# A change to a kernel

A Trainium2 kernel in raw Bass. Each change is traced through the code before it is run; then its result is given, and at the end why.

## The kernel

This version passes the check below. Parts that the changes do not touch are left out, as marked.

~~~python
from contextlib import ExitStack
import numpy as np
import concourse.bass as bass
from concourse import mybir
F32 = mybir.dt.float32
F32R = mybir.dt.float32r
BF16 = mybir.dt.bfloat16
I32 = mybir.dt.int32
ALU = mybir.AluOpType
ACT = mybir.ActivationFunctionType
AX = mybir.AxisListType
P = 128
B, T, D = 8, 256, 128
CTX = 256
PAIRS = B // 2
TT = T // P
NT = 2 * TT
N = 2 * T
EPS = 1e-5
EPS_OUT = 1e-6
GH = 4
# ... lines 22 to 24 left out
H3, D3 = 8, 16
NE = 8
# ... lines 27 to 35 left out
class Attn:
    def __init__(self, name, groups_of_batch, halves, scale, srow):
        self.name, self.gpb, self.halves, self.scale, self.srow = name, groups_of_batch, halves, scale, srow
        self.groups = 2 * groups_of_batch
        self.items = GH * halves
        self.keys = 2 * P * halves
A0 = Attn("L0", H0 // GH, 1, float(D0) ** -0.5, D0)
# ... lines 43 to 72 stand in the diff
         ("nullv", H0 // 2 * P), ("wout0", H0 // 2 * D), ("sel0", H0 // 2 * P), ("wcT", D),
         ("a1", D), ("a2", D)]
LATE = [("wr", D), ("wk", D), ("wv", D), ("mu", 2), ("win", D), ("gres", 1),
        ("wq2", 4 * P), ("wk2", 4 * P), ("perm2", 4 * P), ("wv2", D), ("wp2", 2 * D), ("rt2", NE),
        ("bg2", NE * FT2), ("b12", NE * FT2), ("gb", 9), ("b2e", D), ("etri", NE * NE),
        ("wq3", 4 * P), ("wk3", 2 * 4 * P), ("bq3", 4), ("bk3", 4), ("msel", 4), ("wv3", 2 * D),
        ("wox3", D), ("wo3", 2 * D), ("rt3", NE), ("fw1", E3 * F3), ("fb1", E3 * FT3),
# ... lines 80 to 83 left out
def signals():
# ... lines 85 to 92 left out
    for a in (A0, A2, A3):
        g, n = a.groups, a.name
        s.update({f"{n}proj": 2 * g, f"{n}score": 8 * g, f"{n}max": 8 * g, f"{n}mt": g, f"{n}mte": g,
                  f"{n}mrow": 16 * g, f"{n}st": a.items * g, f"{n}p": a.items * g,
                  f"{n}pv": a.halves * g})
    s.update(L0act=2 * 2 * A0.groups, L0qkr=2 * A0.groups, L0v=8, L0ve=8, L0o=A0.groups, L0oe=A0.groups,
             L0nul=2, L0pn=2, L0rr=2, L0r=8, L0rm=8, L0y=2, L0ys=2, L0yr=2, L0yx=2, L0init=1, xlb=1)
    s.update(f_a=1, f_r=1, f_k=1, f_rp=1, f_kp=1, f_th=1, f_kr=1, f_ka=1, f_v=1)
    s.update(L1w=1, L1y=1, L1fy=1, L1fb=1, L1ft=1)
    s.update(L2bp=2 * A2.groups, L2k=A2.groups, L2q=GH * A2.groups, L2v=1, L2ve=4, L2ext=1,
             L2init=1, L2xb=1)
    s.update(L3tm=2 * A3.groups, L3bp=2 * A3.groups,
             L3k=2 * A3.groups, L3q=GH * A3.groups, L3v=1, L3vt=1, L3ve=1, L3mask=1, L3xb=1)
    for n in ("L2", "L3"):
        s.update({f"{n}oe": 2, f"{n}tn": 2, f"{n}on": 2, f"{n}tb": 2, f"{n}ont": 2, f"{n}y": 2,
                  f"{n}yx": 2})
# ... lines 109 to 115 left out
def program(nc, t, steps):
# ... lines 117 to 119 left out
    with ExitStack() as ctx:
        def sb(name, shape, dt=F32, where=None):
            return (where or ctx).enter_context(nc.sbuf_tensor(name + "_sb", shape, dt))
        S = {n: ctx.enter_context(nc.semaphore(n + "_sem")) for n in sig}
# ... lines 124 to 127 left out
        xb = sb("xb", [P, NT, D])
        xn = sb("xn", [P, NT, D])
        xnT = sb("xnT", [P, N])
# ... lines 131 to 166 left out
        on = sb("on", [P, NT, P])
# ... lines 168 to 200 left out
        oe = hb[:, 0, :]
        ont = hb[:, 1, :].rearrange("p (n d) -> p n d", n=NT)
# ... lines 203 to 205 left out
        bank = [ctx.enter_context(nc.psum_tensor(f"bank{i}", [P, 512], F32)) for i in range(8)]
        SB_, TB, OB, PJ, PX = bank[0:2], bank[2:4], bank[4:6], bank[6], bank[7]
# ... lines 208 to 221 left out
        def four(ap):
            return ap.rearrange("p (n d) -> p n d", n=NT)
# ... lines 224 to 230 left out
        def _(sp):
# ... lines 232 to 245 left out
            with sp.Fori(0, PAIRS) as it:
# ... lines 247 to 249 left out
                def rows_of_maxima(a):
                    for u in range(a.groups):
                        sp.wait_ge(S[a.name + "mte"], at_cut(a.name + "mte", u + 1))
                        dst, src = stack_row(a, u)
                        sp.dma_start(dst, src).then_inc(S[a.name + "mrow"], 16)
# ... lines 255 to 271 left out
                sp.dma_start(t["out"][it].rearrange("p (n d) -> p n d", n=NT), xb[:, :, :]).then_inc(S["stored"], 16)
# ... lines 273 to 276 left out
        def _(pe):
            mm = nc.tensor.matmul
            ident = w["ident"]
# ... lines 280 to 293 left out
            with pe.Fori(0, PAIRS) as it:
                regs = turn(pe, it)
                def at(name, n=None):
                    return count(pe, regs, name, n)
# ... lines 298 to 336 left out
                def project0(u, q):
# ... lines 338 to 348 left out
                def project2(u, q):
# ... lines 350 to 353 left out
                    if q == 0:
                        m = mm(PJ[:, 0:T], w["wq2"][:, sl], xnT[:, b * T:(b + 1) * T], start=True, stop=True)
                    else:
                        mm(PJ[:, 0:T], w["perm2"][:, sl], ctxT[:, 0, b, :], start=True, stop=True)
                        m = mm(PJ[:, T:2 * T], w["wk2"][:, sl], xnT[:, b * T:(b + 1) * T],
                               start=True, stop=True, skip_group_check=True)
                    m.then_inc(S["L2proj"], 1)
                def project3(u, q):
                    b, s = u // A3.gpb, 2 * (u % A3.gpb) + q
# ... lines 363 to 365 left out
                    mm(PJ[:, 0:T], w["wq3"][:, s * P:(s + 1) * P], xnT[:, b * T:(b + 1) * T], start=True, stop=True)
                    for k in range(2):
                        m = mm(PJ[:, T:2 * T], w["wk3"][:, (k * 4 + s) * P:(k * 4 + s + 1) * P], ctxT[:, k, b, :],
                               start=(k == 0), stop=(k == 1), skip_group_check=True)
                    m.then_inc(S["L3proj"], 1)
                def scores(a, u, c):
                    for i in range(TT):
# ... lines 373 to 375 left out
                        dst = SB_[n % 2]
                        if a is A0:
# ... lines 378 to 380 left out
                            m = mm(dst[:, 0:T + 2], qkr0[rows, u % 2, c // 2, 0, i * P:(i + 1) * P],
                                   qkr0[rows, u % 2, c // 2, 1, :],
                                   start=True, stop=True)
                        elif a is A2:
# ... lines 385 to 387 left out
                            m = mm(dst[:, :], q2[0:MROW, u % RING, c, i * P:(i + 1) * P], k2[0:MROW, u % RING, :],
                                   start=True, stop=True)
                        else:
# ... lines 391 to 393 left out
                            m = mm(dst[:, 0:T], q3[0:MROW, u % RING, c, i * P:(i + 1) * P],
                                   k3[0:MROW, u % RING, c // 2, :], start=True, stop=True)
                        m.then_inc(S[a.name + "score"], 1)
                def turn_maxima(a, u):
# ... lines 398 to 405 stand in the diff
                    m.then_inc(S[a.name + "mt"], 1)
                def scores_T(a, u, h, c):
                    n = a.items * u + GH * h + c
# ... lines 409 to 412 left out
                    dst = TB[n % 2]
                    for j in range(2):
                        key = slice((2 * h + j) * P, (2 * h + j + 1) * P)
                        if a is A0:
                            k, q = qk0[0:D0 + 1, u % RING, c, 1, key], qk0[0:D0 + 1, u % RING, c, 0, 0:T]
                        elif a is A2:
# ... lines 419 to 421 left out
                        m = mm(dst[:, j * T:(j + 1) * T], k, q, start=(j == 0), stop=(j == 1), skip_group_check=True)
                    m.then_inc(S[a.name + "st"], 1)
                def values(a, u, h):
                    pe.wait_ge(S[a.name + "p"], at(a.name + "p", a.items * u + GH * (h + 1)))
                    b, g = u // a.gpb, u % a.gpb
                    buf = (a.halves * u + h) % 2
                    if a is A0:
                        if u:
                            pe.wait_ge(S["L0oe"], at("L0oe", u))
                        for q in range(2):
                            for j in range(2):
                                for c in range(2):
                                    head = GH * g + 2 * q + c
                                    m = mm(OB[0][64 * c:64 * c + 64, q * T:(q + 1) * T],
                                           v0[:, b, j, head * D0:(head + 1) * D0],
                                           pbuf[:, buf, 2 * q + c, j * T:(j + 1) * T],
                                           start=(j == 0), stop=(j == 1), skip_group_check=True)
# ... lines 439 to 441 left out
                        for j in range(2):
                            for c in range(GH):
                                m = mm(OB[1][32 * c:32 * c + 32, 0:T], w["esum"][:, g * 32:(g + 1) * 32],
                                       pbuf[:, buf, c, j * T:(j + 1) * T],
                                       start=(g == j == 0), stop=(g == a.gpb - 1 and j == 1), skip_group_check=True)
                        m.then_inc(S["L0pv"], 1)
                        return
                    if b and g == h == 0:
                        pe.wait_ge(S[a.name + "oe"], at(a.name + "oe", 1))
                    vv = v2 if a is A2 else v3
                    of_set = H2 // (2 * GH) if a is A2 else 1
                    s, first = g // of_set, g % of_set == 0
                    for j in range(2):
                        for c in range(GH):
                            m = mm(OB[0][32 * c:32 * c + 32, s * T:(s + 1) * T], vv[:, b, 2 * h + j, GH * g + c, :],
                                   pbuf[:, buf, c, j * T:(j + 1) * T], start=(first and h == j == 0),
                                   stop=(g % of_set == of_set - 1 and h == a.halves - 1 and j == 1),
                                   skip_group_check=True)
                    m.then_inc(S[a.name + "pv"], 1)
                def finish0(b):
                    pe.wait_ge(S["L0mte"], at("L0mte", A0.gpb * (b + 1) if b else A0.gpb + 1))
                    mm(PX[:, 0:T], wn0[:, :], xnT[:, b * T:(b + 1) * T], start=True, stop=False, skip_group_check=True)
                    for i in range(TT):
                        m = mm(PX[:, i * P:(i + 1) * P], nmS[:, b, i, :], ident[:, :], start=False, stop=(i == 1),
                               skip_group_check=True)
                    m.then_inc(S["L0nul"], 1)
                    pe.wait_ge(S["L0rr"], at("L0rr", b + 1))
                    for q in range(4):
                        dst = PX if q % 2 == 0 else OB[1]
                        if q >= 2:
                            pe.wait_ge(S["L0rm"], at("L0rm", 4 * b + q - 1))
                        for k in range(2):
                            m = mm(dst[:, k * T:(k + 1) * T], w["sel0"][:, (2 * q + k) * P:(2 * q + k + 1) * P],
                                   rr[:, :], start=(k == 0), stop=(k == 1), skip_group_check=True)
                        m.then_inc(S["L0r"], 1)
                    pe.wait_ge(S["L0rm"], at("L0rm", 4 * b + 4))
                    for i in range(TT):
                        for q in range(H0 // 2):
                            mm(PX[:, i * P:(i + 1) * P], oT0[:, q, i * P:(i + 1) * P], w["wout0"][:, q * D:(q + 1) * D],
                               start=(i == q == 0), stop=False, skip_group_check=True)
# ... lines 482 to 510 stand in the diff
                            project(u, n)
                        elif step == "scores":
                            scores(a, u, n)
                        elif step == "before":
                            before()
                        elif step == "turn":
                            turn_maxima(a, u)
                        elif step == "exp":
# ... lines 519 to 526 stand in the diff
                        for j in range(TT):
                            for f in range(2):
                                if n >= 2:
# ... lines 530 to 537 left out
                def values2():
                    for n in range(NT):
                        m = mm(TB[0][:, n * P:(n + 1) * P], xnT[:, n * P:(n + 1) * P], w["wv2"][:, :],
                               start=(n == 0), stop=True, skip_group_check=True)
# ... lines 542 to 544 left out
                def values3():
                    for n in range(NT):
                        for k in range(2):
                            m = mm(TB[0][:, n * P:(n + 1) * P], ctxT[:, k, n // TT, (n % TT) * P:(n % TT + 1) * P],
                                   w["wv3"][:, k * D:(k + 1) * D], start=(n == k == 0), stop=(k == 1),
                                   skip_group_check=True)
                    m.then_inc(S["L3v"], 1)
                    pe.wait_ge(S["L3ve"], at("L3ve"))
                def tokens_by(lhs, wgt, dst, name):
                    for n in range(NT):
                        m = mm(dst[:, n * P:(n + 1) * P], lhs[:, n * P:(n + 1) * P], wgt, start=(n == 0), stop=True,
                               skip_group_check=True)
                    m.then_inc(S[name], 1)
                def route(part, n, rt_):
                    pe.wait_ge(S["xT"], at("xT", part + 1))
                    for k in range(NT):
                        m = mm(PJ[:, k * NE:(k + 1) * NE], xnT[:, k * P:(k + 1) * P], rt_[:, :], start=(k == 0),
                               stop=True, skip_group_check=True)
                    m.then_inc(S[n + "lg"], 1)
                def gate_bias(n, b2):
                    pe.wait_ge(S[n + "gate"], at(n + "gate"))
                    for k in range(NT):
                        m = pe.transpose(PX[0:NE, k * P:(k + 1) * P], gates[:, k, :], ident[:, :])
                    m.then_inc(S[n + "gt"], 1)
                    pe.wait_ge(S[n + "gts"], at(n + "gts"))
                    for k in range(NT):
                        m = mm(PJ[:, k * P:(k + 1) * P], gT[:, k * P:(k + 1) * P], b2, start=(k == 0), stop=True,
                               skip_group_check=True)
                    m.then_inc(S[n + "bias"], 1)
                depool_1()
                norm_transposes(0)
                depool_2()
                pe.wait_ge(S["xT"], at("xT", 1))
# ... lines 578 to 584 stand in the diff
                mm(TB[0][:, :], w["wk"][:, :], xk, start=True, stop=True).then_inc(S["f_kp"], 1)
                pe.wait_ge(S["f_r"], at("f_r"))
                tokens_by(xr, w["wr"][:, :], SB_[0], "f_rp")
# ... lines 588 to 592 left out
                tokens_by(xnT, win[:, :], SB_[0], "L1y")
                norm_transposes(3)
                pe.wait_ge(S["xT"], at("xT", 4))
                tokens_by(xnT, wc[:, :], SB_[1], "L1fy")
# ... lines 597 to 603 stand in the diff
                    e, f = n // FT2, n % FT2
                    pe.wait_ge(S["g_h"], at("g_h", n + 1))
                    if f == 0 and e >= 2:
                        pe.wait_ge(S["g_ty"], at("g_ty", e - 1))
                    for k in range(NT):
                        m = mm(OB[e % 2][:, k * P:(k + 1) * P], hb[:, n % 3, k * P:(k + 1) * P],
                               stream[:, e % 2, 2, f * P:(f + 1) * P], start=(f == 0 and k == 0), stop=(f == FT2 - 1),
                               skip_group_check=True)
                    m.then_inc(S["g_y"], 1)
                for n in range(NE * FT2):
# ... lines 614 to 618 left out
                    mm(SB_[n % 2][:, :], stream[:, e % 2, 1, f * P:(f + 1) * P], xnT[:, :], start=True, stop=True)\
# ... lines 620 to 622 left out
                    mm(TB[n % 2][:, :], stream[:, e % 2, 0, f * P:(f + 1) * P], xnT[:, :], start=True, stop=True)\
# ... lines 624 to 626 left out
                    if n:
                        expert_out2(n - 1)
                expert_out2(NE * FT2 - 1)
# ... lines 630 to 636 stand in the diff
                    e, f = n // FT3, n % FT3
                    pe.wait_ge(S["h_h"], at("h_h", n + 1))
                    if f == 0 and e >= 2:
                        pe.wait_ge(S["h_ty"], at("h_ty", e - 1))
                    for k in range(NT):
                        m = mm(OB[e % 2][:, k * P:(k + 1) * P], hb[:, n % 3, k * P:(k + 1) * P],
                               w["fw2"][:, n * D:(n + 1) * D], start=(f == 0 and k == 0), stop=(f == FT3 - 1),
                               skip_group_check=True)
                    m.then_inc(S["h_y"], 1)
                for n in range(E3 * FT3):
                    if n >= 2:
                        pe.wait_ge(S["h_h"], at("h_h", n - 1))
                    mm(SB_[n % 2][:, :], w["fw1"][:, n * P:(n + 1) * P], xnT[:, :], start=True, stop=True)\
# ... lines 650 to 656 left out
        def _(act):
            f = nc.scalar.activation
            act.wait_ge(S["pre_pe"], 3)
            f(wcomb[:, :], bank[2][:, 0:D], ACT.Copy).then_inc(S["pre_act"], 1)
            with act.Fori(0, PAIRS) as it:
                regs = turn(act, it)
                def at(name, n=None):
                    return count(act, regs, name, n)
                def norm_out(part):
                    act.wait_ge(S["tr"], at("tr", part + 1))
                    f(xnT[:, :], PX[:, :], ACT.Copy).then_inc(S["xT"], 1)
                def turned(a, u):
# ... lines 669 to 671 left out
                    f((mT if a is A0 else mTr)[:, :], PX[0:GH, 0:T], ACT.Copy).then_inc(S[a.name + "mte"], 1)
                def exps(a, u, n):
                    k = a.items * u + n
                    act.wait_ge(S[a.name + "st"], at(a.name + "st", k + 1))
                    j = a.halves * u + n // GH
                    if n % GH == 0 and j >= 2:
                        act.wait_ge(S[a.name + "pv"], at(a.name + "pv", j - 1))
                    f(pbuf[:, j % 2, n % GH, :], TB[k % 2][:, :], ACT.Exp, scale=a.scale).then_inc(S[a.name + "p"], 1)
                def take0(u, q):
                    n = 2 * u + q
                    act.wait_ge(S["L0proj"], at("L0proj", n + 1))
                    if u >= RING:
                        act.wait_ge(S["L0st"], at("L0st", A0.items * (u - RING + 1)))
                    for c in range(2):
                        f(qk0[0:D0, u % RING, 2 * q + c, :, 0:T],
                          PJ[64 * c:64 * c + 64, :].rearrange("p (k t) -> p k t", k=2), ACT.Copy)\
                            .then_inc(S["L0act"], 1)
                def take2(u, q):
# ... lines 690 to 694 left out
                    if q == 0:
                        f(bpart[0][:, 0:T], PJ[:, 0:T], ACT.Copy, scale=gb[:, 0:1]).then_inc(S["L2bp"], 1)
# ... lines 697 to 699 left out
                def take3(u, q):
# ... lines 701 to 705 left out
                        act.wait_ge(S["L3k"], at("L3k", n - 1))
                    f(bpart[n % 2][:, 0:T], masked[:, 0:T], ACT.Copy, scale=gb[:, 4:5])
                    f(bpart[n % 2][:, T:2 * T], masked[:, T:2 * T], ACT.Copy, scale=gb[:, 6:7])\
# ... lines 709 to 715 stand in the diff
                        elif step == "turn":
                            turned(a, u)
# ... lines 718 to 724 stand in the diff
                        b, j, h = n // 4, n // 2 % 2, n % 2
                        if n:
                            act.wait_ge(S["L0ve"], at("L0ve", n))
                        f(v0[:, b, j, h * 512:(h + 1) * 512], TB[n % 2][:, :], ACT.Copy).then_inc(S["L0ve"], 1)
                def v2_out():
                    act.wait_ge(S["L2v"], at("L2v"))
                    for b in range(2):
                        for k in range(2):
                            dst = v2[:, b, 2:4, :, 9 * k:9 * k + D2].rearrange("p j (s k c) d -> p j s k c d", s=2, k=2)[:, :, :, k]
# ... lines 734 to 751 stand in the diff
                    m = f(unused, ctxN[:, n, :], ACT.Square, accum_out=ss[:, n:n + 1])
                m.then_inc(S["p_ss"], 1)
                act.wait_ge(S["p_ss"], at("p_ss"))
                norm_out(0)
                act.wait_ge(S["p_dep"], at("p_dep"))
                f(dep, four(TB[0][:, :]), ACT.Copy).then_inc(S["p_deps"], 1)
                attention(A0, take0, v0_out, tail0)
# ... lines 759 to 768 left out
                attention(A2, take2, v2_out, tail(A2))
# ... lines 770 to 773 left out
                def gates_out(n):
                    act.wait_ge(S[n + "gt"], at(n + "gt"))
                    f(gT[:, :], PX[0:NE, :], ACT.Copy).then_inc(S[n + "gts"], 1)
# ... lines 777 to 785 left out
                attention(A3, take3, lambda: None, tail(A3))
# ... lines 787 to 796 left out
        def _(dve):
# ... lines 798 to 828 left out
            with dve.Fori(0, PAIRS) as it:
# ... lines 830 to 832 left out
                def at(name, n=None):
                    return count(dve, regs, name, n)
# ... lines 835 to 854 left out
                def maxima(a, u, c):
                    for i in range(TT):
                        n = 8 * u + TT * c + i
                        dve.wait_ge(S[a.name + "score"], at(a.name + "score", n + 1))
                        if a is A0:
                            dst = nmS[:, u // a.gpb, i, 32 * c + u % a.gpb:32 * c + u % a.gpb + 1]
                            width = T + 2
                        else:
                            if u >= 2 and c == i == 0:
                                dve.wait_ge(S[a.name + "mt"], at(a.name + "mt", u - 1))
                            dst = nm[:, u % 2, i, c:c + 1]
                            width = 2 * T if a is A2 else T
                        v.tensor_reduce(dst, SB_[n % 2][:, 0:width], AX.X, ALU.max, negate=True)\
# ... lines 868 to 880 left out
                def split2(u, q):
                    gb = w["gb"]
                    dve.wait_ge(S["L2bp"], at("L2bp", 2 * u + q + 1))
                    if u >= RING:
                        dve.wait_ge(S["L2st"], at("L2st", A2.items * (u - RING + 1)))
# ... lines 886 to 891 left out
                def mask3(u, q):
                    b, n = u // A3.gpb, 2 * u + q
                    s = 2 * (u % A3.gpb) + q
# ... lines 895 to 902 left out
                def split3(u, q):
# ... lines 904 to 907 left out
                    if u >= RING:
                        dve.wait_ge(S["L3st"], at("L3st", A3.items * (u - RING + 1)))
                    v.scalar_tensor_tensor(k3[:, u % RING, q, :], masked[:, T:2 * T], gb[:, 7:8],
                                           bpart[n % 2][:, T:2 * T].bitcast(F32), ALU.mult, ALU.add)\
                        .then_inc(S["L3k"], 1)
                    for c in range(2):
# ... lines 914 to 927 stand in the diff
                            before()
# ... lines 929 to 935 stand in the diff
                        dve.wait_ge(S["L0ve"], at("L0ve", n))
                        b, j, h = n // 4, n // 2 % 2, n % 2
                        v.tensor_copy(v0[:, b, j, h * 512:(h + 1) * 512], TB[n % 2][:, :]).then_inc(S["L0ve"], 1)
                def out0(u):
                    dve.wait_ge(S["L0o"], at("L0o", u + 1))
                    if u == A0.gpb:
                        dve.wait_ge(S["L0y"], at("L0y", 1))
# ... lines 943 to 949 stand in the diff
                        dve.wait_ge(S["L0r"], at("L0r", 4 * b))
                    link(v.tensor_tensor(rr[:, :], OB[1][:, 0:T], pn[:, :], ALU.add))
                    link(v.reciprocal(rr[:, :], rr[:, :]))
                    v.tensor_tensor(pn[:, :], pn[:, :], rr[:, :], ALU.mult).then_inc(S["L0rr"], 1)
                    dve.wait_ge(S["L0oe"], at("L0oe", A0.gpb * (b + 1)))
                    for q in range(4):
                        dve.wait_ge(S["L0r"], at("L0r", 4 * b + q + 1))
                        src = PX if q % 2 == 0 else OB[1]
                        o = oT0[:, 2 * q:2 * q + 2, :]
                        v.tensor_tensor(o, src[:, :].rearrange("p (k t) -> p k t", k=2), o, ALU.mult)\
                            .then_inc(S["L0rm"], 1)
                    dve.wait_ge(S["L0y"], at("L0y", b + 1))
                    for i in range(TT):
                        k = mark(v.bn_stats(st6[:, i, :], PX[:, i * P:(i + 1) * P]))
                    after(k)
                    for i in range(TT):
                        m = v.bn_aggr(mv[:, i, :], st6[:, i, :])
                    m.then_inc(S["L0ys"], 1)
                    dve.wait_ge(S["L0yr"], at("L0yr", b + 1))
                    for i in range(TT):
                        xt = x[:, b * TT + i, :]
                        link(v.tensor_scalar(xt, PX[:, i * P:(i + 1) * P], mv[:, i, 0:1], rs[:, i:i + 1], ALU.subtract,
                                             ALU.mult))
                        link(v.tensor_tensor(xt, xt, r["ls0"][:, :], ALU.mult))
                        m = v.tensor_tensor(xt, xt, xb[:, b * TT + i, :], ALU.add)
# ... lines 975 to 1001 stand in the diff
                    v.tensor_tensor(gl[:, 0, :].rearrange("p (n d) -> p n d", n=NT), four(TB[0][:, :]),
                                    r["bv3"][:, None, :].broadcast_to([P, NT, D]), ALU.add).then_inc(S["L3vt"], 1)
# ... lines 1004 to 1006 left out
                    for n in range(NT):
                        m = v.tensor_scalar(v3[:, n // TT, n % TT, :, 0:D3],
# ... lines 1009 to 1027 left out
                v.tensor_scalar(bds[:, :, :], four(SB_[0][:, :]), 1.0, None, ALU.min).then_inc(S["p_bds"], 1)
# ... lines 1029 to 1035 left out
                v.tensor_tensor(pdb[:, :, :], four(TB[1][:, :]), r["bin"][:, None, :].broadcast_to([P, NT, D]), ALU.add)\
                    .then_inc(S["p_pds"], 1)
                dve.wait_ge(S["xlb"], at("xlb"))
                attention(A0, round0, lambda u, q: None, v0_out, out0, tail0)
                dve.wait_ge(S["L0yx"], at("L0yx"))
# ... lines 1041 to 1043 left out
                v.scalar_tensor_tensor(xk, xnT[:, :], mu[:, 1:2], hb[:, 1, :], ALU.mult, ALU.add).then_inc(S["f_k"], 1)
                v.scalar_tensor_tensor(xr, xnT[:, :], mu[:, 0:1], hb[:, 0, :], ALU.mult, ALU.add).then_inc(S["f_r"], 1)
# ... lines 1046 to 1064 left out
                def route(n, bias):
# ... lines 1066 to 1082 left out
                    before = w["etri"][:, :].rearrange("p (a b) -> p a b", a=NE)[:, None, :, :].broadcast_to([P, NT, NE, NE])
# ... lines 1084 to 1089 left out
                def weigh(n, e, bank_, sem_y, y_n, sem_ty, sem_acc, gated=True):
# ... lines 1091 to 1093 left out
                    dst = (tmp, tmp2)[e % 2]
# ... lines 1095 to 1100 left out
                for n in range(NE * FT2):
# ... lines 1102 to 1107 left out
                    if n == 2:
                        dve.wait_ge(S["L2bias"], at("L2bias"))
                        v.tensor_tensor(x[:, :, :], four(PJ[:, :]), x[:, :, :], ALU.add).then_inc(S["L2acc0"], 1)
# ... lines 1111 to 1121 left out
                for n in range(E3 * FT3):
                    if n == 2:
                        dve.wait_ge(S["L3bias"], at("L3bias"))
                        dve.wait_ge(S["sb2x"], at("sb2x"))
                        v.tensor_tensor(x[:, :, :], four(PJ[:, :]), xb[:, :, :], ALU.add).then_inc(S["L3acc0"], 1)
# ... lines 1127 to 1131 left out
        def _(pool):
# ... lines 1133 to 1154 left out
            with pool.Fori(0, PAIRS) as it:
                regs = turn(pool, it)
                def at(name, n=None):
                    return count(pool, regs, name, n, cut=True)
# ... lines 1159 to 1162 left out
                def inv_std(src, dst, scale, eps, signal, k=1):
                    n = dst.shape[1]
                    link(g.tensor_scalar(rt[:, 0:n], src, scale, eps, ALU.mult, ALU.add))
                    g.tensor_tensor(dst, rt[:, 0:n], half[:, 0:n], ALU.pow).then_inc(S[signal], 1)
# ... lines 1167 to 1170 left out
                def tail0(b):
                    pool.wait_ge(S["L0ys"], at("L0ys", b + 1))
                    inv_std(mv[:, 0:TT, 1], rs[:, 0:TT], 1.0, EPS_OUT, "L0yr", b + 1)
# ... lines 1174 to 1178 left out
                g.tensor_tensor(xb[:, :, :], xin[:, :, :], bcast(r["lb0"]), ALU.add).then_inc(S["xlb"], 1)
# ... lines 1180 to 1205 left out
                g.tensor_tensor(xb[:, :, :], x[:, :, :], bcast(r["bp2"]), ALU.add).then_inc(S["L2xb"], 1)
                pool.wait_ge(S["L2init"], at("L2init"))
                for b in range(2):
                    for j in range(TT):
                        for k in range(2):
                            dst = v2[:, b, j, :, 9 * k:9 * k + D2].rearrange("p (s k c) d -> p s k c d", s=2, k=2)
# ... lines 1212 to 1216 left out
                for e in range(NE):
# ... lines 1218 to 1220 left out
                    g.tensor_tensor(x[:, :, :], x[:, :, :], four((tmp, tmp2)[e % 2][:, :]), ALU.add).then_inc(S["g_acc"], 1)
                norm(6)
                g.tensor_tensor(xb[:, :, :], x[:, :, :], bcast(r["bo3"]), ALU.add).then_inc(S["L3xb"], 1)
# ... lines 1224 to 1240 left out
                for e in range(E3):
# ... lines 1242 to 1244 left out
                    dst = x
                    if e == E3 - 1:
                        dst = xb
# ... lines 1248 to 1252 left out
def layouts(a):
# ... lines 1254 to 1268 left out
    step = 1e-3
# ... lines 1270 to 1317 left out
        at = 32 * cc + 9 * (u % 2)
# ... lines 1319 to 1343 left out
    ws, wt, wo = f("L3_xattn_W_src"), f("L3_xattn_W_tgt"), f("L3_xattn_W_out")
    bs, bt = f("L3_xattn_b_src"), f("L3_xattn_b_tgt")
    wq, wk, bq, bk = z(P, 4, P), z(P, 2, 4, P), z(P, 4), z(P, 4)
    wo3 = z(P, 2, D)
# ... lines 1348 to 1356 left out
        at = 32 * (h % GH)
# ... lines 1358 to 1396 left out
~~~

## The check

Each version is built for the chip and then run in the instruction-level simulator with its race detector on. The run must end, and the outputs must be finite and agree with the reference within bounds. A version can fail by a data race, a semaphore race, a deadlock, NaN or inf, wrong values, a read of memory that it has not written, or a refusal by the build. The simulator fills memory that was never written with NaN and refuses most reads of bytes that still belong to an earlier tile.

## Change 1, to the kernel above

~~~diff
--- before.py
+++ after.py
@@ -43,30 +43,51 @@
 A2 = Attn("L2", H2 // GH, 2, float(D2) ** -0.5, MROW)
 A3 = Attn("L3", H3 // GH, 1, float(D3) ** -0.5, MROW)
 def order(a):
-    yield from (("project", u, q) for u in range(2) for q in range(2))
+    for q in range(2):
+        yield "project", 0, q
+        yield "take", 0, q
+    for q in range(2):
+        yield "split", 0, q
+    yield "before", 0, 0
     yield from (("scores", 0, c) for c in range(GH))
-    yield "before", 0, 0
+    yield "project", 1, 0
+    yield "take", 1, 0
     yield "turn", 0, 0
+    yield "project", 1, 1
+    yield "take", 1, 1
+    for q in range(2):
+        yield "split", 1, q
     late = []
-    quarter = a.items // 4
     for u in range(a.groups):
-        for n in range(a.items):
-            if u + 1 < a.groups and n in (0, quarter):
-                yield "scores", u + 1, 2 * (n // quarter)
-            if u + 2 < a.groups and n >= 2 * quarter and n % quarter == 0:
-                yield "project", u + 2, n // quarter - 2
-            if u + 1 < a.groups and n == 2 * quarter:
+        near, far = u + 1 < a.groups, u + 2 < a.groups
+        for k in range(4):
+            if near and k < 2:
+                yield "scores", u + 1, 2 * k
+            if far and k >= 2:
+                yield "project", u + 2, k - 2
+            if near and k == 2:
                 yield "turn", u + 1, 0
-            yield "exp", u, n
-            if u + 1 < a.groups and n in (0, quarter):
-                yield "scores", u + 1, 2 * (n // quarter) + 1
-            if late and n % GH == 1:
-                yield from late
-                late = []
-            if n % GH == GH - 1:
-                late.append(("values", u, n // GH))
-                if n == a.items - 1 and u % a.gpb == a.gpb - 1:
-                    late.append(("tail", u // a.gpb, 0))
+            for n in range(k * a.items // 4, (k + 1) * a.items // 4):
+                yield "exp", u, n
+                if n == k * a.items // 4:
+                    if near and k < 2:
+                        yield "scores", u + 1, 2 * k + 1
+                    if near and u and k == 0:
+                        yield "take", u + 1, 1
+                    if near and u and k == 1:
+                        yield "split", u + 1, 1
+                    if far and k == 2:
+                        yield "take", u + 2, 0
+                if late and (late[0][0] != "values" or n % GH == 1):
+                    yield late.pop(0)
+                    if late and late[0][0] == "tail" and late[0][2] == 0:
+                        yield late.pop(0)
+                if n % GH == GH - 1:
+                    late.append(("values", u, n // GH))
+                    if n == a.items - 1 and u % a.gpb == a.gpb - 1:
+                        late += [("tail", u // a.gpb, phase) for phase in range(3)]
+            if far and k == (2 if a is A2 else 3):
+                yield "split", u + 2, 0
     yield from late
 EARLY = [("wq0", H0 * D0), ("ident", P), ("wk0", 2 * H0 * D0), ("wv0", 2 * H0 * D0),
          ("tri", 2 * T), ("decay", 2 * T), ("iota", T), ("srow", 2), ("nkcol", 1), ("esum", 4 * 32),
@@ -398,8 +419,8 @@
                     pe.wait_ge(S[a.name + "max"], at(a.name + "max", 8 * (u + 1)))
                     if u:
                         pe.wait_ge(S[a.name + "mte"], at(a.name + "mte", u))
-                    if u == a.gpb + 1:
-                        pe.wait_ge(S[a.name + "yx"], at(a.name + "yx", 1))
+                    if a is A0 and u == a.gpb + 1:
+                        pe.wait_ge(S["L0yx"], at("L0yx", 1))
                     for i in range(TT):
                         src = nmS[:, u // a.gpb, i, u % a.gpb:P:32] if a is A0 else nm[:, u % 2, i, :]
                         m = pe.transpose(PX[0:GH, i * P:(i + 1) * P], src, ident[:, :])
@@ -482,29 +503,34 @@
                         m = mm(PX[:, i * P:(i + 1) * P], pn[:, i * P:(i + 1) * P], nvw[:, :], start=False, stop=True,
                                skip_group_check=True)
                     m.then_inc(S["L0y"], 1)
-                def finish(a, b):
+                def finish(a, b, phase):
                     n = a.name
-                    pe.wait_ge(S[n + "oe"], at(n + "oe", b + 1))
-                    pe.wait_ge(S[n + "mte"], at(n + "mte", a.gpb * (b + 1) if b else a.gpb + 1))
-                    for i in range(TT):
-                        for s in range(2):
-                            m = pe.transpose(PX[:, (2 * i + s) * P:(2 * i + s + 1) * P],
-                                             oe[:, s * T + i * P:s * T + (i + 1) * P], ident[:, :])
-                    m.then_inc(S[n + "tn"], 1)
-                    pe.wait_ge(S[n + "on"], at(n + "on", b + 1))
-                    for k in range(NT):
-                        m = pe.transpose(OB[1][:, k * P:(k + 1) * P], on[:, k, :], ident[:, :])
-                    m.then_inc(S[n + "tb"], 1)
-                    pe.wait_ge(S[n + "ont"], at(n + "ont", b + 1))
-                    wo = w["wp2"] if a is A2 else w["wo3"]
-                    for i in range(TT):
-                        if a is A3:
-                            mm(PX[:, i * P:(i + 1) * P], xnT[:, b * T + i * P:b * T + (i + 1) * P], w["wox3"][:, :],
-                               start=(i == 0), stop=False, skip_group_check=True)
-                        for s in range(2):
-                            m = mm(PX[:, i * P:(i + 1) * P], ont[:, 2 * i + s, :], wo[:, s * D:(s + 1) * D],
-                                   start=(a is A2 and i == s == 0), stop=(s == 1), skip_group_check=True)
-                    m.then_inc(S[n + "y"], 1)
+                    if phase == 0:
+                        pe.wait_ge(S[n + "oe"], at(n + "oe", b + 1))
+                        if b:
+                            pe.wait_ge(S[n + "yx"], at(n + "yx", b))
+                        for i in range(TT):
+                            for s in range(2):
+                                m = pe.transpose(OB[1][:, (2 * i + s) * P:(2 * i + s + 1) * P],
+                                                 oe[:, s * T + i * P:s * T + (i + 1) * P], ident[:, :])
+                        m.then_inc(S[n + "tn"], 1)
+                    elif phase == 1:
+                        pe.wait_ge(S[n + "on"], at(n + "on", b + 1))
+                        for k in range(NT):
+                            m = pe.transpose(OB[1][:, k * P:(k + 1) * P], on[:, k, :], ident[:, :])
+                        m.then_inc(S[n + "tb"], 1)
+                    else:
+                        pe.wait_ge(S[n + "ont"], at(n + "ont", b + 1))
+                        wo = w["wp2"] if a is A2 else w["wo3"]
+                        for i in range(TT):
+                            dst = OB[1][:, i * P:(i + 1) * P]
+                            if a is A3:
+                                mm(dst, xnT[:, b * T + i * P:b * T + (i + 1) * P], w["wox3"][:, :],
+                                   start=(i == 0), stop=False, skip_group_check=True)
+                            for s in range(2):
+                                m = mm(dst, ont[:, 2 * i + s, :], wo[:, s * D:(s + 1) * D],
+                                       start=(a is A2 and i == s == 0), stop=(s == 1), skip_group_check=True)
+                        m.then_inc(S[n + "y"], 1)
                 def attention(a, project, before, tail):
                     for step, u, n in order(a):
                         if step == "project":
@@ -519,8 +545,8 @@
                             scores_T(a, u, n // GH, n % GH)
                         elif step == "values":
                             values(a, u, n)
-                        else:
-                            tail(u)
+                        elif step == "tail":
+                            tail(u, n)
                 def values0():
                     n = 0
                     for b in range(2):
@@ -578,7 +604,7 @@
                 pe.wait_ge(S["L0init"], at("L0init"))
                 depool_3()
                 pe.wait_ge(S["p_pds"], at("p_pds"))
-                attention(A0, project0, values0, finish0)
+                attention(A0, project0, values0, lambda b, phase: finish0(b) if phase == 0 else None)
                 norm_transposes(1)
                 pe.wait_ge(S["w_late"], 16 * len(LATE))
                 pe.wait_ge(S["f_k"], at("f_k"))
@@ -597,7 +623,7 @@
                 norm_transposes(4)
                 pe.wait_ge(S["xT"], at("xT", 5))
                 pe.wait_ge(S["L2init"], at("L2init"))
-                attention(A2, project2, values2, lambda b: finish(A2, b))
+                attention(A2, project2, values2, lambda b, phase: finish(A2, b, phase))
                 norm_transposes(5)
                 route(5, "L2", w["rt2"])
                 def expert_out2(n):
@@ -630,7 +656,7 @@
                 norm_transposes(6)
                 pe.wait_ge(S["xT"], at("xT", 7))
                 pe.wait_ge(S["L3mask"], at("L3mask"))
-                attention(A3, project3, values3, lambda b: finish(A3, b))
+                attention(A3, project3, values3, lambda b, phase: finish(A3, b, phase))
                 norm_transposes(7)
                 route(7, "L3", w["rt3"])
                 def expert_out3(n):
@@ -709,7 +735,7 @@
                         .then_inc(S["L3bp"], 1)
                 def attention(a, take, before, tail):
                     for step, u, n in order(a):
-                        if step == "project":
+                        if step == "take":
                             take(u, n)
                         elif step == "before":
                             before()
@@ -718,7 +744,7 @@
                         elif step == "exp":
                             exps(a, u, n)
                         elif step == "tail":
-                            tail(u)
+                            tail(u, n)
                 def v0_out():
                     for n in range(0, 8, 2):
                         act.wait_ge(S["L0v"], at("L0v", n + 1))
@@ -734,18 +760,22 @@
                             src = TB[0][:, b * T:(b + 1) * T].rearrange("p (j s k c d) -> p j s k c d", j=2, s=2, k=2, c=4)[:, :, :, k]
                             f(dst.rearrange("p j s c d -> p (j s) c d"), src.rearrange("p j s c d -> p (j s) c d"),
                               ACT.Copy).then_inc(S["L2ve"], 1)
-                def tail0(b):
+                def tail0(b, phase):
+                    if phase:
+                        return
                     act.wait_ge(S["L0nul"], at("L0nul", b + 1))
                     if b:
                         act.wait_ge(S["L0y"], at("L0y", b))
                     f(pn[:, :], PX[:, 0:T], ACT.Exp, scale=A0.scale).then_inc(S["L0pn"], 1)
                 def tail(a):
                     n = a.name
-                    def run(b):
-                        act.wait_ge(S[n + "pv"], at(n + "pv", a.halves * a.gpb * (b + 1)))
-                        f(oe, OB[0][:, :], ACT.Copy).then_inc(S[n + "oe"], 1)
-                        act.wait_ge(S[n + "tb"], at(n + "tb", b + 1))
-                        f(ont, four(OB[1][:, :]), ACT.Copy).then_inc(S[n + "ont"], 1)
+                    def run(b, phase):
+                        if phase == 0:
+                            act.wait_ge(S[n + "pv"], at(n + "pv", a.halves * a.gpb * (b + 1)))
+                            f(oe, OB[0][:, :], ACT.Copy).then_inc(S[n + "oe"], 1)
+                        if phase == 1:
+                            act.wait_ge(S[n + "tb"], at(n + "tb", b + 1))
+                            f(ont, four(OB[1][:, :]), ACT.Copy).then_inc(S[n + "ont"], 1)
                     return run
                 act.wait_ge(S["ctx_in"], at("ctx_in"))
                 for n, unused in enumerate((xnT[:, 0:CTX], xnT[:, CTX:2 * CTX], pn[:, :], rr[:, :])):
@@ -914,14 +944,11 @@
                         q_low(q3[:, u % RING], 2 * q + c, slice(SLOT3 * c, SLOT3 * (c + 1)), masked, gb[:, 5:6],
                               bpart[n % 2], "L3q")
                 def attention(a, take, split, before, out, tail):
-                    behind = None
                     for step, u, n in order(a):
-                        if behind and (step == "project" or n == GH - 1 or u == 0 and step == "scores"):
-                            split(*behind)
-                            behind = None
-                        if step == "project":
+                        if step == "take":
                             take(u, n)
-                            behind = (u, n)
+                        elif step == "split":
+                            split(u, n)
                         elif step == "scores":
                             maxima(a, u, n)
                         elif step == "before":
@@ -929,7 +956,7 @@
                         elif step == "values":
                             out(u)
                         elif step == "tail":
-                            tail(u)
+                            tail(u, n)
                 def v0_out():
                     for n in range(1, 8, 2):
                         dve.wait_ge(S["L0v"], at("L0v", n + 1))
@@ -943,7 +970,9 @@
                     g = u % A0.gpb
                     v.tensor_copy(oT0[:, 2 * g:2 * g + 2, :], OB[0][:, :].rearrange("p (k t) -> p k t", k=2))\
                         .then_inc(S["L0oe"], 1)
-                def tail0(b):
+                def tail0(b, phase):
+                    if phase:
+                        return
                     dve.wait_ge(S["L0pn"], at("L0pn", b + 1))
                     dve.wait_ge(S["L0pv"], at("L0pv", A0.gpb * (b + 1)))
                     if b:
@@ -975,27 +1004,33 @@
                     m.then_inc(S["L0yx"], 1)
                 def tail(a):
                     n = a.name
-                    def run(b):
+                    def output(b):
+                        dve.wait_ge(S[n + "y"], at(n + "y", b + 1))
+                        if b == 0:
+                            dve.wait_ge(S[n + "xb"], at(n + "xb"))
+                        xs = x[:, b * TT:(b + 1) * TT, :]
+                        m = v.tensor_tensor(xs, OB[1][:, 0:T].rearrange("p (i d) -> p i d", i=TT),
+                                            xb[:, b * TT:(b + 1) * TT, :], ALU.add)
+                        m.then_inc(S[n + "yx"], 1)
+                    def run(b, phase):
+                        if phase == 1:
+                            return
+                        if phase == 2:
+                            output(b)
+                            return
                         dve.wait_ge(S[n + "tn"], at(n + "tn", b + 1))
                         if a is A2:
-                            px = PX[:, :].rearrange("p (g w) -> p g w", w=32)[:, :, 0:18].rearrange("p g (k w) -> p g k w", k=2)
+                            px = OB[1][:, :].rearrange("p (g w) -> p g w", w=32)[:, :, 0:18].rearrange("p g (k w) -> p g k w", k=2)
                             o = on[:, :, :].rearrange("p n (c w) -> p (n c) w", w=32)[:, :, 0:18].rearrange("p g (k w) -> p g k w", k=2)
                             rc = rr[:, 0:32].rearrange("p (g k w) -> p g k w", k=2, w=1)
                             link(v.reciprocal(rc, px[:, :, :, D2:D2 + 1]))
                             v.tensor_tensor(o, px, rc.broadcast_to([P, 16, 2, D2 + 1]), ALU.mult).then_inc(S[n + "on"], 1)
                         else:
-                            px = PX[:, :].rearrange("p (g w) -> p g w", w=32)[:, :, 0:D3 + 1]
+                            px = OB[1][:, :].rearrange("p (g w) -> p g w", w=32)[:, :, 0:D3 + 1]
                             o = on[:, :, :].rearrange("p n (c w) -> p (n c) w", w=32)[:, :, 0:D3 + 1]
                             rc = rr[:, 0:16].rearrange("p (g w) -> p g w", w=1)
                             link(v.reciprocal(rc, px[:, :, D3:D3 + 1]))
                             v.tensor_tensor(o, px, rc.broadcast_to([P, 16, D3 + 1]), ALU.mult).then_inc(S[n + "on"], 1)
-                        dve.wait_ge(S[n + "y"], at(n + "y", b + 1))
-                        if b == 0:
-                            dve.wait_ge(S[n + "xb"], at(n + "xb"))
-                        xs = x[:, b * TT:(b + 1) * TT, :]
-                        m = v.tensor_tensor(xs, PX[:, 0:T].rearrange("p (i d) -> p i d", i=TT),
-                                            xb[:, b * TT:(b + 1) * TT, :], ALU.add)
-                        m.then_inc(S[n + "yx"], 1)
                     return run
                 def v3_out():
                     dve.wait_ge(S["L3v"], at("L3v"))
~~~

### Trace

1. Hunks, in order.
   - `order(a)`: "project" no longer implies the reader's step. New steps "take" and "split" appear, "tail" has three phases, and "before" moves ahead of `scores(0, c)`.
   - `turn_maxima`: the wait on `yx` is kept only for A0.
   - PE `finish`: three phases; the transposes and the output move from `PX` to `OB[1]`; the `mte` wait goes; a wait on `yx` is added for b = 1.
   - PE `attention` and its calls: `tail(u, n)`, with `finish0` only in phase 0.
   - ACT `attention`: `take` on step "take". `tail0` and `tail` are split by phase.
   - DVE `attention`: `behind` is removed; "take" and "split" are explicit. `tail` is split, reads `OB[1]`, and its output comes in phase 2.

2. Sizes. A3: `H3, D3 = 8, 16`, so gpb = 2, groups = 4, halves = 1, items = 4. A0: v0 has 2 x 512 columns per token tile; items = 4. A2: halves = 2, items = 8; of_set is `H2 // (2 * GH)`, and two sets make gpb = H2/4. The four `q` passes fit eight head pairs. The constant for H2 is not printed; `wp2` with two blocks, and `broadcast_to([P, 16, 2, D2 + 1])` over 2 token tiles, fit 16 heads, so gpb = 4 and groups = 8.

3. Prologue in the new order. PE issues P(0,0), P(0,1), before, scores(0,0..3), P(1,0), turn 0, P(1,1). DVE runs take 00, take 01, split 00, split 01, before, maxima(0,0..3), take 10, take 11, split 10, split 11. Does P(1,1) need split(1,0), which stands after take(1,1)? For DVE, split(1,0) waits `L2bp` at 3, which ACT gives from take(1,0), ahead of `turned`. What DVE does at "take" in A2 is in lines left out. Nothing printed closes a cycle here, because groups 0 and 1 have all their splits before the loop.

4. A3's mask in the prologue. `mask3(0,1)` now runs before `split3(0,0)`, where `behind` put the split first. Is `masked` one buffer? `bpart[n % 2]` is double; the lines that bind `masked` are left out, so this stays open. From n = 2 on, mask n follows split n-2 on the DVE queue in the new order.

5. Loop for u = 0. near and far hold. k=0: scores(1,0), exp, scores(1,1); `near and u` is false, so there is no take. k=1: scores(1,2), exp, scores(1,3). k=2: project(2,0), turn 1, exp, take(2,0), and for A2 split(2,0) at the end of the quarter. k=3: project(2,1), exps; for A0 and A3 split(2,0) follows. Note that project(2,1) has been issued, but neither take(2,1) nor split(2,1) has been yielded.

6. Loop for u = 1. k=0 yields scores(2,0), exp(1,0), scores(2,1), take(2,1). k=1 yields scores(2,2), the first exp of the quarter, scores(2,3), split(2,1). So scores(2,0) and (2,1) precede take(2,1), and all four score steps precede split(2,1).

7. A0 under this order. scores(2,0) and (2,1) read `qkr0[rows, u % 2, c // 2, ...]` with c // 2 = 0, made by take(2,0) in u = 0. scores(2,2) reads index 1, made by take(2,1), which stands in k=0 before it. A0's split is `lambda u, q: None`. PJ is released by take(2,0) before project(2,1), and by take(2,1) before project(3,0) at k=2. A0 gets through on the printed lines.

8. A2 under this order: what does scores(2,0) read? `q2[0:MROW, u % RING, c, ...]` against `k2[0:MROW, u % RING, :]`. The key product comes only from project2 with q = 1: `mm(PJ[:, T:2 * T], w["wk2"][:, sl], xnT...)`, under the `else` of `if q == 0`. So k2 of group 2 comes out of PJ only through take(2,1) or split(2,1), whichever engine writes it. Every c needs it, c = 0 included.

9. Suppose DVE writes k2 in split2(2,1). DVE's stream in u = 1 begins with maxima(2,0), which waits `S[a.name + "score"]` for 8*2 + 1 = 17. That increment comes from PE's scores(2,0). PE cannot rightly issue it before k2 is written, and split(2,1) lies on DVE behind maxima(2,0) through (2,3). Each waits for the other.

10. Suppose instead ACT writes k2 in take2(2,1). ACT's stream has exp(1,0) first, and that waits `L2st` at items*1 + 1 = 9. `scores_T(1,0)` is issued on PE after scores(2,0) in the same order. PE stops at scores(2,0), so ACT never reaches take(2,1). This route closes into a cycle too.

11. Could PE skip the wait? Lines 385 to 387, just before the A2 matmul, are left out. Counters `L2k=A2.groups` and `L2q=GH * A2.groups` exist, one for each group's keys and one for each head, and PE is the reader of those tiles. Without a wait, the matmul would read k2 before its write; in that case a passing outcome is no nearer.

12. The earlier code for comparison: split(2,1) was triggered by `n == GH - 1` or the next "project", all within group 0's items for A3, and in group 0's second half for A2. That was before scores(2,0). The removed `behind` block held that order.

13. A3 has the same shape: scores(2,2) reads `k3[0:MROW, u % RING, c // 2, :]` with c // 2 = 1, written by `split3` with q = 1, and DVE has maxima(2,2) (wait 8*2 + 4 + 1 = 21) ahead of it.

14. The tail, briefly. `OB[1]` carries tn, tb, y in turn. Phase 1 overwrites it after `on`, the output after `ont`, and b = 1 phase 0 waits `yx` at 1. `oe` is rewritten by ACT for b = 1 after `ont` of b = 0, which stood behind PE's transposes. A2 and A3 values write `OB[0]`, and A3's `OB[1]` group starts with `start=(i == 0)`. No fault found.

15. Weighing: A2's group 2 gives a circular wait on every schedule, met after A0 finishes and before A3. The `masked` question of step 4 comes later and is unresolved. The forecast is a deadlock in A2 between PE's scores(2,0) and the DVE or ACT step that supplies its keys.

Verdict before the run: it deadlocks (chance of passing: 6 in 100).

### Result

The version deadlocked.

~~~text
DeadlockException: Deadlock detected!
simulate(): machine quiescent with 8 timeline(s) still parked — deadlock:
  Core 0: DVE waits for PE, PE waits for DVE.
  The program has branches, so an instruction said to be still to come may never run.
  Core 0: DVE is stuck at I-4831 (RegisterAlu, just before kernel.py:897): L2score_sem (Sem141) is 16 and must be >= 17. PE I-1272 (Matmult, kernel.py:409) adds 1 on each pass of its loop, and PE is stuck in that loop at I-1390; 63 more instructions would add to it.
  Core 0: PE is stuck at I-1390 (Matmult, kernel.py:409): L2k_sem (Sem190) is 2 and must be >= 3. DVE I-4765 (TensorScalarPtr, kernel.py:920) adds 1 on each pass of its loop, and DVE is stuck in that loop at I-4831; 7 more instructions would add to it.
  Core 0: PL is stuck at I-5938 (TensorScalarPtr, kernel.py:1200): mv_sem (Sem114) is 5 and must be >= 6. DVE I-4160 (BNStatsAggregate, kernel.py:878) adds 1 on each pass of its loop, and DVE is stuck in that loop at I-4831; 7 more instructions would add to it.
  Core 0: SP is stuck at I-177 (DMACopy, kernel.py:275): L2mte_sem (Sem144) is 2 and must be >= 3. ACT I-3382 (Activation, kernel.py:698) adds 1 on each pass of its loop, and ACT is stuck in that loop at I-3424; 7 more instructions would add to it.
  Core 0: ACT is stuck at I-3424 (RegisterAlu, just before kernel.py:705): L2st_sem (Sem146) is 8 and must be >= 9. PE I-1316 (Matmult, kernel.py:443) adds 1 on each pass of its loop, and PE is st
~~~

## Why change 1 failed

Another version passed the same check. Against the failing version:

~~~diff
--- before.py
+++ after.py
@@ -63,8 +63,8 @@
         for k in range(4):
             if near and k < 2:
                 yield "scores", u + 1, 2 * k
-            if far and k >= 2:
-                yield "project", u + 2, k - 2
+            if far and k == 3:
+                yield "project", u + 2, 1
             if near and k == 2:
                 yield "turn", u + 1, 0
             for n in range(k * a.items // 4, (k + 1) * a.items // 4):
@@ -72,10 +72,6 @@
                 if n == k * a.items // 4:
                     if near and k < 2:
                         yield "scores", u + 1, 2 * k + 1
-                    if near and u and k == 0:
-                        yield "take", u + 1, 1
-                    if near and u and k == 1:
-                        yield "split", u + 1, 1
                     if far and k == 2:
                         yield "take", u + 2, 0
                 if late and (late[0][0] != "values" or n % GH == 1):
@@ -86,8 +82,13 @@
                     late.append(("values", u, n // GH))
                     if n == a.items - 1 and u % a.gpb == a.gpb - 1:
                         late += [("tail", u // a.gpb, phase) for phase in range(3)]
-            if far and k == (2 if a is A2 else 3):
+            if far and k == 1:
+                yield "project", u + 2, 0
+            if far and k == 2:
                 yield "split", u + 2, 0
+            if far and k == 3:
+                yield "take", u + 2, 1
+                yield "split", u + 2, 1
     yield from late
 EARLY = [("wq0", H0 * D0), ("ident", P), ("wk0", 2 * H0 * D0), ("wv0", 2 * H0 * D0),
          ("tri", 2 * T), ("decay", 2 * T), ("iota", T), ("srow", 2), ("nkcol", 1), ("esum", 4 * 32),
~~~

The order was broken by the new `order(a)`. For u = 1 it yields `"scores", 2, 0` in the first quarter, and only afterwards `yield "take", u + 1, 1` and, a quarter later, `yield "split", u + 1, 1`.

A2's keys for group 2 come from the q = 1 step of `project2`, which holds the product with `w["wk2"]`. They are counted by `L2k`, one per group, in a DVE instruction.
- PE stops at the `scores(2,0)` matmul: `L2k_sem` is 2 and must be 3.
- DVE stops in `maxima(2,0)`: `L2score_sem` is 16 and must reach 8*2 + 0 + 0 + 1 = 17, so its step that makes the keys, later on the same queue, never runs.
- ACT is blocked too: exp(1,0) needs `L2st` 9 and has 8, because `scores_T(1,0)` stands behind `scores(2,0)` on PE. So `take(2,1)`, which feeds the split, cannot run either.

Which DVE slot calls `split2` for A2 is left out, but both slots are late.

The repair deletes the two late yields and puts `"take", u + 2, 1` and `"split", u + 2, 1` at the end of `k == 3`, one group earlier, before `scores(2,0)`. That cures the cycle.

The deciding rule comes from code and message: a wait whose increment lies behind it in a closed circle never ends. A chip would hang as well (not run); the Trainium skill's page on debugging hangs names unsatisfiable semaphore waits as a cause.

The trace in hindsight. The forecast was right. Steps 6 and 8 to 10 decided it; 17 and 9 match the message exactly, and its 63 and 7 further increments agree with step 2's eight groups.

Step 12 is false for A2: "That was before scores(2,0)". The old `behind` was set at `project(2,1)` (n = 6 of group 0). Neither exp 6, exp 7 nor `scores(2,0)` meets its condition; the first hit is `scores(2,3)`. So that block did not protect A2's keys; the A2 call on DVE is left out. The version before the change passed with the same call and the same wait on PE, so `split2` must sit in A2's take slot. Step 9's place for it, "behind maxima(2,0) through (2,3)", is then wrong too: at take(2,1) it stands behind (2,0) and (2,1) only, and the cycle is the same. For A3 it holds.

Steps 9 to 11 branched over left-out lines; the message settles DVE as counter of `L2k` and PE's wait. Step 4's doubt is settled for the simulator: the passing version keeps that prologue. Step 13's second cycle (not run) is absent there.

To carry over. When a generator that drives several engines' queues is reordered, check for a middle group that every step making an operand is yielded before the first step that consumes it, since a consumer's waiting partner on the producer's own queue closes a cycle.
